# Adjacency-masked multi-head attention with residual add and layer normalisation

A Trainium2 kernel in raw Bass, and a series of changes to it. Each change is traced through the code, then its result is given.

The kernel takes 128 graphs of 128 rows in 32 groups of four; 31 groups run in `Fori` loops and the last is written out after them. The sync engine loads `x_in` and `mask` and stores `y`, TensorE transposes and multiplies, ScalarE rounds operands to `F32R` and computes the exponentials, VectorE forms the low parts, masks scores and normalises, and Pool builds the mask, fills `y` with `x` plus `bv` and scales the probabilities. Each float32 operand of the projections, scores and attention products is split into a high and a low `F32R` part, so that matmuls keep more precision. The three weight matrices are first staged through the four slots of `y` in 18 pieces. Counting semaphores order the engines: most producing instructions increment on completion, and consumers in the groups wait for counts computed from the group index.

## The reference

~~~python
import numpy as np
import jax
import jax.numpy as jnp
def _softmax(x, axis=-1):
    return jax.nn.softmax(x, axis=axis)
def _gelu(x):
    return jax.nn.gelu(x, approximate=True)
def _silu(x):
    return jax.nn.silu(x)
def _sigmoid(x):
    return jax.nn.sigmoid(x)
def _layernorm(x, axis=-1, eps=1e-5):
    m = jnp.mean(x, axis=axis, keepdims=True)
    v = jnp.var(x, axis=axis, keepdims=True)
    return (x - m) / jnp.sqrt(v + eps)
def _scatter_add(tgt, idx, src, axis=0):
    return tgt.at[idx].add(src)
def _segment_sum(src, seg, n):
    return jax.ops.segment_sum(src, seg, n)
kernel_name = 'mk_adj_resnorm_d1_adj_768_e9c01b'
def setup_inputs(seed: int = 0):
    np.random.seed(seed)
    _w = jnp.asarray
    def _rec_inputs():
        import jax
        import jax.numpy as jnp
        _gk = jax.random.key(seed)
        x = -0.0001538 + 1 * jax.random.normal(jax.random.fold_in(_gk, 1), (128, 128, 768), jnp.float32)
        _a = jax.random.bernoulli(jax.random.fold_in(_gk, 2), 0.0625, (128, 128, 128))
        _af = _a.astype(jnp.float32)
        _af = _af * jax.random.uniform(jax.random.fold_in(_gk, 3), (128, 128, 128), jnp.float32, 0.05, 0.999992)
        adj = _af
        return x, adj
    x, adj = _rec_inputs()
    def _L0_gnn_setup():
        import jax, jax.numpy as jnp
        import numpy as np
        B, N, D, H = (8, 1024, 768, 12)
        HD = D // H
        def _split_heads(x):
            b, n, _ = x.shape
            return x.reshape(b, n, H, HD).transpose(0, 2, 1, 3)
        key = jax.random.key(seed)
        ks = jax.random.split(key, 10)
        input_graph = jax.random.normal(ks[0], (B, N, D), dtype=jnp.float32)
        u = jax.random.uniform(ks[1], (B, N, N), dtype=jnp.float32)
        keep = jax.random.uniform(ks[2], (B, N, N)) < 0.15
        adj = jnp.where(keep, u, 0.0)
        s = 1.0 / np.sqrt(D)
        Wq = jax.random.normal(ks[3], (D, D), dtype=jnp.float32) * s
        bq = jnp.zeros((D,), dtype=jnp.float32)
        Wk = jax.random.normal(ks[4], (D, D), dtype=jnp.float32) * s
        bk = jnp.zeros((D,), dtype=jnp.float32)
        Wv = jax.random.normal(ks[5], (D, D), dtype=jnp.float32) * s
        bv = jnp.zeros((D,), dtype=jnp.float32)
        beta = jnp.asarray(0.1, dtype=jnp.float32)
        return {'input_graph': input_graph, 'adj': adj, 'Wq': Wq, 'bq': bq, 'Wk': Wk, 'bk': bk, 'Wv': Wv, 'bv': bv, 'beta': beta}
    _L0_gnn_all = _L0_gnn_setup()
    _L0_gnn_in = {k: v for k, v in _L0_gnn_all.items() if k in ('Wq', 'bq', 'Wk', 'bk', 'Wv', 'bv', 'beta', )}
    del _L0_gnn_all
    return {
        "x": x,
        "adj": adj,
        "L0_gnn_Wq": _L0_gnn_in["Wq"],
        "L0_gnn_bq": _L0_gnn_in["bq"],
        "L0_gnn_Wk": _L0_gnn_in["Wk"],
        "L0_gnn_bk": _L0_gnn_in["bk"],
        "L0_gnn_Wv": _L0_gnn_in["Wv"],
        "L0_gnn_bv": _L0_gnn_in["bv"],
        "L0_gnn_beta": _L0_gnn_in["beta"],
    }
def reference(x, adj, L0_gnn_Wq, L0_gnn_bq, L0_gnn_Wk, L0_gnn_bk, L0_gnn_Wv, L0_gnn_bv, L0_gnn_beta):
    import jax
    import jax.numpy as jnp
    def _L0_gnn_ref(input_graph, adj, Wq, bq, Wk, bk, Wv, bv, beta):
        import jax, jax.numpy as jnp
        import numpy as np
        B, N, D, H = (8, 1024, 768, 12)
        HD = D // H
        def _split_heads(x):
            b, n, _ = x.shape
            return x.reshape(b, n, H, HD).transpose(0, 2, 1, 3)
        q = _split_heads(input_graph @ Wq + bq)
        k = _split_heads(input_graph @ Wk + bk)
        v = _split_heads(input_graph @ Wv + bv)
        scores = jnp.einsum('bhqd,bhkd->bhqk', q, k) / jnp.sqrt(jnp.asarray(HD, input_graph.dtype))
        adj_e = adj[:, None, :, :]
        scores = scores + beta * adj_e
        scores = jnp.where(adj_e > 0, scores, jnp.asarray(-9000000000000000.0, scores.dtype))
        probs = jax.nn.softmax(scores, axis=-1)
        out = jnp.einsum('bhqk,bhkd->bhqd', probs, v)
        return out.transpose(0, 2, 1, 3).reshape(input_graph.shape[0], input_graph.shape[1], D)
    x = _layernorm(x + _L0_gnn_ref(x, adj, L0_gnn_Wq, L0_gnn_bq, L0_gnn_Wk, L0_gnn_bk, L0_gnn_Wv, L0_gnn_bv, L0_gnn_beta), axis=-1)
    return x
_drawn_inputs = setup_inputs
def setup_inputs(seed=0):
    import zlib
    import numpy as np
    out = dict(_drawn_inputs(seed))
    spreads = {'L0_gnn_bq': (0.0, 0.1), 'L0_gnn_bk': (0.0, 0.1), 'L0_gnn_bv': (0.0, 0.1)}
    factors = {}
    for name, (base, spread) in spreads.items():
        noise = np.random.default_rng([zlib.crc32(name.encode()), seed]).standard_normal(out[name].shape)
        drawn = base * np.exp(spread * noise) if base else spread * noise
        out[name] = jnp.asarray(drawn.astype(out[name].dtype))
    for name, factor in factors.items():
        out[name] = (out[name] * factor).astype(out[name].dtype)
    return out
~~~

## The kernel

This version passes the check below.

~~~python
from contextlib import ExitStack
import concourse.bass as bass
from concourse import mybir
F32 = mybir.dt.float32
F32R = mybir.dt.float32r
ACT = mybir.ActivationFunctionType
ALU = mybir.AluOpType
AX = mybir.AxisListType
EPS = 1e-5
MASKED = -9000000000000000.0
def resnorm_attention(nc, x, adj, Wq, bq, Wk, bk, Wv, bv, beta, out):
    B, N, D = x.shape
    P = 128
    assert N == P and D % P == 0
    HD = 64
    HEADS = D // HD
    C = D // P
    PAIRS = HEADS // 2
    GB = 4
    GROUPS = B // GB
    ROWS = GB * N
    VH = D // 2
    SCALE = HD ** -0.5
    Q_AT = [0, 2, 4, 4 + 2 + GB, 4 + 4 + GB, 4 + 6 + GB]
    V1_AT = 6
    X_AT = 2 * PAIRS + GB
    V0_AT = X_AT + 2 * GB
    TILES = V0_AT + GB
    FIRST_TILES = 3 * GB
    HALVES = 2 * PAIRS
    x_g = x.rearrange("(n g) r d -> n r g d", g=GB)
    out_g = out.rearrange("(n g) r d -> n r g d", g=GB)
    adj_g = adj.rearrange("(n g) r k -> n r g k", g=GB)
    ctx = ExitStack()
    with ctx:
        def sb(name, shape, dt=F32):
            return ctx.enter_context(nc.sbuf_tensor(name, shape, dt))
        def sem(name):
            return ctx.enter_context(nc.semaphore(name))
        w_hi = sb("w_hi", [P, C, 3 * D], F32R)
        w_lo = sb("w_lo", [P, C, 3 * D], F32R)
        x_in = sb("x_in", [P, GB, D])
        xT_hi = sb("xT_hi", [P, C, ROWS], F32R)
        xT_lo = sb("xT_lo", [P, C, ROWS], F32R)
        y = sb("y", [P, GB, D])
        v = sb("v", [P, GB, HEADS, 2, HD], F32R)
        q_hi = sb("q_hi", [P, ROWS], F32R)
        q_lo = sb("q_lo", [P, ROWS], F32R)
        k_hi = sb("k_hi", [P, GB, 2, N], F32R)
        k_lo = sb("k_lo", [P, GB, 2, N], F32R)
        probs = sb("probs", [P, 2 * GB, N])
        pT_hi = sb("pT_hi", [P, GB, N], F32R)
        pT_lo = sb("pT_lo", [P, GB, N], F32R)
        mask = sb("mask", [P, GB, N])
        closed = sb("closed", [P, 2, N])
        ident = sb("ident", [P, P])
        bv_all = sb("bv_all", [P, D])
        bq_col = sb("bq_col", [P, PAIRS])
        bk_col = sb("bk_col", [P, PAIRS])
        beta_col = sb("beta_col", [P, 1])
        negmax = sb("negmax", [P, 2 * GB])
        rowsum = sb("rowsum", [P, 2 * GB])
        rinv = sb("rinv", [P, 2 * GB])
        stats = sb("stats", [P, GB, 2, 6])
        moments = sb("moments", [P, GB, 2])
        std = sb("std", [P, GB])
        rstd = sb("rstd", [P, GB])
        eps = sb("eps", [P, 1])
        def bank(name):
            return ctx.enter_context(nc.psum_tensor(name, [P, 512], F32))
        proj_ps = [bank("proj_ps0"), bank("proj_ps1")]
        score_ps = [bank("score_ps0"), bank("score_ps1")]
        pT_ps = [bank("pT_ps0"), bank("pT_ps1")]
        attn_ps = [bank("attn_ps0"), bank("attn_ps1")]
        w_loaded = [sem(f"w_loaded{s}") for s in range(GB)]
        w_rounded = sem("w_rounded")
        w_split = sem("w_split")
        small_loaded = sem("small_loaded")
        x_loaded = sem("x_loaded")
        adj_loaded = sem("adj_loaded")
        ident_zeroed = sem("ident_zeroed")
        ident_ready = sem("ident_ready")
        k_zeroed = sem("k_zeroed")
        bq_scaled = sem("bq_scaled")
        mask_step = sem("mask_step")
        mask_ready = sem("mask_ready")
        proj_ready = sem("proj_ready")
        proj_hi = sem("proj_hi")
        proj_lo = sem("proj_lo")
        scores_ready = sem("scores_ready")
        scores_masked = sem("scores_masked")
        negmax_ready = sem("negmax_ready")
        exp_ready = sem("exp_ready")
        rinv_ready = sem("rinv_ready")
        probs_ready = sem("probs_ready")
        pT_ready = sem("pT_ready")
        pT_rounded = sem("pT_rounded")
        pT_split = sem("pT_split")
        attn_ready = sem("attn_ready")
        y_half = sem("y_half")
        y_added = sem("y_added")
        y_filled = sem("y_filled")
        y_free = sem("y_free")
        stats_done = sem("stats_done")
        var_ready = sem("var_ready")
        std_ready = sem("std_ready")
        rstd_ready = sem("rstd_ready")
        normed = sem("normed")
        waits_passed = sem("waits_passed")
        pieces = [(w, c, at) for w, at in ((Wv, 2 * D), (Wq, 0), (Wk, D)) for c in range(C)]
        def tile_of(i, k):
            return i * TILES + (FIRST_TILES + k)
        def halves(i, hp, half):
            return i * HALVES + (2 * hp + half + 1)
        def wait_alone(engine, semaphore, value):
            engine.wait_ge(semaphore, value)
            engine.sem_inc(waits_passed, 1)
        block = ctx.enter_context(nc.Block())
        @block.sync
        def _(sp):
            def load_x(i):
                sp.dma_start(x_in[:, :, :], x_g[i]).then_inc(x_loaded, 16)
            def load_adj(i):
                sp.dma_start(mask[:, :, :], adj_g[i]).then_inc(adj_loaded, 16)
            def store_y(i):
                wait_alone(sp, normed, i + 1)
                sp.dma_start(out_g[i], y[:, :, :]).then_inc(y_free, 16)
            load_x(0)
            for n, (w, c, _at) in enumerate(pieces):
                if n >= GB:
                    sp.wait_ge(w_split, n - GB + 1)
                sp.dma_start(y[:, n % GB, :], w[c * P:(c + 1) * P, :]).then_inc(w_loaded[n % GB], 16)
                if n == 0:
                    load_adj(0)
            with sp.Fori(0, GROUPS - 1) as i:
                wait_alone(sp, proj_ready, tile_of(i, V0_AT - TILES))
                wait_alone(sp, y_filled, i + 1)
                load_x(i + 1)
                wait_alone(sp, scores_masked, halves(i, PAIRS - 1, 1))
                load_adj(i + 1)
                store_y(i)
            store_y(GROUPS - 1)
            sp.wait_ge(y_free, 16 * (GROUPS + 1))
        @block.gpsimd
        def _(pool):
            def make_mask(i):
                wait_alone(pool, adj_loaded, (i + 1) * 16)
                for r in range(GB // 2):
                    step = i * (3 * GB // 2) + 3 * r
                    part = mask[:, 2 * r:2 * r + 2, :]
                    pool.tensor_scalar(closed[:, :, :], part, 0.0, MASKED, ALU.is_le, ALU.mult).then_inc(mask_step, 1)
                    wait_alone(pool, mask_step, step + 1)
                    pool.tensor_scalar(part, part, beta_col[:, 0:1], None, ALU.mult).then_inc(mask_step, 1)
                    pool.wait_ge(mask_step, step + 2)
                    done = pool.tensor_tensor(part, part, closed[:, :, :], ALU.add)
                    done.then_inc(mask_step, 1)
                    wait_alone(pool, mask_step, step + 3)
                pool.sem_inc(mask_ready, 1)
            def fill_y(i):
                pool.wait_ge(y_free, i * 16 + 16)
                pool.wait_ge(x_loaded, i * 16 + 16)
                for g in range(GB):
                    done = pool.tensor_tensor(y[:, g, :], x_in[:, g, :], bv_all[:, :], ALU.add)
                done.then_inc(y_filled, 1)
            def normalise_probs(i, hp):
                for half in range(2):
                    pool.wait_ge(rinv_ready, halves(i, hp, half))
                    part = probs[:, half * GB:(half + 1) * GB, :]
                    scale = rinv[:, half * GB:(half + 1) * GB].unsqueeze(2).broadcast_to([P, GB, N])
                    pool.tensor_tensor(part, part, scale, ALU.mult).then_inc(probs_ready, 1)
            def group(i, last):
                normalise_probs(i, 0)
                fill_y(i)
                for hp in range(1, PAIRS):
                    normalise_probs(i, hp)
                if not last:
                    make_mask(i + 1)
            pool.dma_start(bv_all[:, :], bv.unsqueeze(0).broadcast_to([P, D])).then_inc(small_loaded, 16)
            pool.dma_start(beta_col[:, :], beta.unsqueeze(0).broadcast_to([P, 1])).then_inc(small_loaded, 16)
            pool.dma_start(bq_col[:, :], bq.rearrange("(n p) -> p n", p=P),
                           allow_slow_non_contiguous=True).then_inc(small_loaded, 16)
            pool.dma_start(bk_col[:, :], bk.rearrange("(n p) -> p n", p=P),
                           allow_slow_non_contiguous=True).then_inc(small_loaded, 16)
            pool.memset(ident[:, :], 0.0).then_inc(ident_zeroed, 1)
            pool.wait_ge(ident_zeroed, 1)
            pool.affine_select(out=ident[:, :], in_=ident[:, :], compare_op=ALU.not_equal, fill=1.0, base=0,
                               pattern=[[-1, P]], channel_multiplier=1).then_inc(ident_ready, 1)
            pool.memset(eps[:, :], EPS)
            pool.memset(k_hi[:, :, :, :].bitcast(F32), 0.0)
            pool.memset(k_lo[:, :, :, :].bitcast(F32), 0.0).then_inc(k_zeroed, 1)
            pool.wait_ge(small_loaded, 64)
            make_mask(0)
            with pool.Fori(0, GROUPS - 1) as i:
                group(i, False)
            group(GROUPS - 1, True)
        @block.tensor
        def _(pe):
            def project(i, k, at, first, n, m):
                t = tile_of(i, k)
                bank = proj_ps[k % 2]
                if m == 0:
                    pe.wait_ge(proj_lo, t - 1)
                for c in range(m, n):
                    hi = w_hi[:, c, at:at + P]
                    pe.matmul(bank[:, :], hi, xT_hi[:, c, :], start=c == 0, stop=False)
                    pe.matmul(bank[:, :], hi, xT_lo[:, c, :], start=False, stop=False)
                    done = pe.matmul(bank[:, :], w_lo[:, c, at:at + P], xT_hi[:, c, :],
                                     start=False, stop=c == C - 1)
                if n == C:
                    done.then_inc(proj_ready, 1)
            def project_v(i, k, g, v_half):
                t = tile_of(i, k)
                bank = proj_ps[k % 2]
                pe.wait_ge(proj_lo, t if k == V0_AT or k == V0_AT - TILES else t - 1)
                cols = slice(2 * D + v_half * VH, 2 * D + (v_half + 1) * VH)
                rows = slice(g * N, (g + 1) * N)
                for c in range(C):
                    pe.matmul(bank[:, :VH], xT_hi[:, c, rows], w_hi[:, c, cols], start=c == 0, stop=False)
                    pe.matmul(bank[:, :VH], xT_hi[:, c, rows], w_lo[:, c, cols], start=False, stop=False)
                    done = pe.matmul(bank[:, :VH], xT_lo[:, c, rows], w_hi[:, c, cols],
                                     start=False, stop=c == C - 1)
                done.then_inc(proj_ready, 1)
            def transpose_x(i, k, g, x_half, wait=True):
                if wait:
                    pe.wait_ge(proj_lo, tile_of(i, k) - 1)
                for j in range(C // 2):
                    c = x_half * (C // 2) + j
                    done = pe.transpose(proj_ps[k % 2][:, j * N:(j + 1) * N], x_in[:, g, c * P:(c + 1) * P],
                                        ident[:, :])
                done.then_inc(proj_ready, 1)
            def scores(i, hp):
                pe.wait_ge(proj_lo, tile_of(i, Q_AT[hp] + 1) + 1)
                for g in range(GB):
                    to = score_ps[g // 2][:, (g % 2) * 2 * N:(g % 2 + 1) * 2 * N]
                    rows = slice(g * N, (g + 1) * N)
                    pe.matmul(to, q_hi[:, rows], k_hi[:, g, :, :], start=True, stop=False)
                    pe.matmul(to, q_hi[:, rows], k_lo[:, g, :, :], start=False, stop=False)
                    done = pe.matmul(to, q_lo[:, rows], k_hi[:, g, :, :], start=False, stop=True)
                    if g % 2 == 1:
                        done.then_inc(scores_ready, 1)
            def transpose_probs(i, hp):
                for half in range(2):
                    pe.wait_ge(probs_ready, halves(i, hp, half))
                    for j in range(GB):
                        done = pe.transpose(pT_ps[half][:, j * N:(j + 1) * N], probs[:, half * GB + j, :],
                                            ident[:, :])
                    done.then_inc(pT_ready, 1)
            def attend(i, hp, half):
                pe.wait_ge(pT_split, halves(i, hp, half))
                if hp > 0:
                    pe.wait_ge(y_added, halves(i, hp - 1, half))
                for j in range(GB):
                    g, h = 2 * half + j // 2, 2 * hp + j % 2
                    to = attn_ps[half][:, j * 2 * HD:(j + 1) * 2 * HD]
                    pe.matmul(to, pT_hi[:, j, :], v[:, g, h, :, :], start=True, stop=False)
                    done = pe.matmul(to, pT_lo[:, j, :], v[:, g, h, :, :], start=False, stop=True)
                done.then_inc(attn_ready, 1)
            def group(i, last):
                for hp in range(PAIRS):
                    k = Q_AT[hp]
                    if hp == PAIRS // 2:
                        for g in range(GB):
                            project_v(i, V1_AT + g, g, 1)
                    project(i, k, hp * P, True, C // 2, 0)
                    if hp >= 2:
                        transpose_probs(i, hp - 2)
                    project(i, k, hp * P, True, C, C // 2)
                    if hp >= 1:
                        scores(i, hp - 1)
                    if hp >= 2:
                        attend(i, hp - 2, 0)
                    project(i, k + 1, D + hp * P, True, C, 0)
                    if hp >= 2:
                        attend(i, hp - 2, 1)
                if last:
                    transpose_probs(i, PAIRS - 2)
                    scores(i, PAIRS - 1)
                    attend(i, PAIRS - 2, 0)
                    attend(i, PAIRS - 2, 1)
                    transpose_probs(i, PAIRS - 1)
                    attend(i, PAIRS - 1, 0)
                    attend(i, PAIRS - 1, 1)
                    return
                pe.wait_ge(x_loaded, i * 16 + 32)
                between = [lambda: transpose_probs(i, PAIRS - 2), lambda: scores(i, PAIRS - 1),
                           lambda: attend(i, PAIRS - 2, 0), lambda: attend(i, PAIRS - 2, 1)]
                for g in range(GB):
                    transpose_x(i, X_AT + 2 * g, g, 0)
                    transpose_x(i, X_AT + 2 * g + 1, g, 1)
                    between[g]()
                project_v(i, V0_AT, 0, 0)
                project_v(i, V0_AT + 1, 1, 0)
                transpose_probs(i, PAIRS - 1)
                project_v(i, V0_AT + 2, 2, 0)
                attend(i, PAIRS - 1, 0)
                project_v(i, V0_AT + 3, 3, 0)
                attend(i, PAIRS - 1, 1)
            pe.wait_ge(x_loaded, 16)
            pe.wait_ge(ident_ready, 1)
            for g in range(GB):
                for x_half in range(2):
                    k = X_AT + 2 * g + x_half - TILES
                    transpose_x(0, k, g, x_half, wait=g > 0)
            pe.wait_ge(w_split, C)
            for g in range(GB):
                project_v(0, V0_AT + g - TILES, g, 0)
            pe.wait_ge(w_split, 3 * C)
            with pe.Fori(0, GROUPS - 1) as i:
                group(i, False)
            group(GROUPS - 1, True)
        @block.scalar
        def _(act):
            def q_rounded(i, hp):
                t = tile_of(i, Q_AT[hp])
                act.wait_ge(proj_ready, t + 1)
                if hp > 0:
                    act.wait_ge(scores_ready, halves(i, hp - 1, 1))
                act.activation(q_hi[:, :], proj_ps[Q_AT[hp] % 2][:, :], ACT.Identity,
                               bias=bq_col[:, hp:hp + 1]).then_inc(proj_hi, 1)
            def k_rounded(i, hp):
                k = Q_AT[hp] + 1
                act.wait_ge(proj_ready, tile_of(i, k) + 1)
                for h in range(2):
                    part = slice(h * HD, (h + 1) * HD)
                    done = act.activation(k_hi[part, :, h, :],
                                          proj_ps[k % 2][part, :].rearrange("p (g n) -> p g n", g=GB),
                                          ACT.Identity, bias=bk_col[part, hp:hp + 1])
                done.then_inc(proj_hi, 1)
            def v_rounded(i, k, g, v_half):
                act.wait_ge(proj_ready, tile_of(i, k) + 1)
                heads = slice(v_half * HEADS // 2, (v_half + 1) * HEADS // 2)
                act.activation(v[:, g, heads, 0, :], proj_ps[k % 2][:, :VH].rearrange("p (h d) -> p h d", d=HD),
                               ACT.Copy).then_inc(proj_hi, 1)
            def x_rounded(i, k, g, x_half):
                act.wait_ge(proj_ready, tile_of(i, k) + 1)
                chunks = slice(x_half * C // 2, (x_half + 1) * C // 2)
                act.activation(xT_hi[:, chunks, g * N:(g + 1) * N],
                               proj_ps[k % 2][:, :C // 2 * N].rearrange("p (c n) -> p c n", n=N),
                               ACT.Copy).then_inc(proj_hi, 1)
            def pT_hi_of(i, hp, half):
                act.wait_ge(pT_ready, halves(i, hp, half))
                if half == 1:
                    act.wait_ge(attn_ready, halves(i, hp, 0))
                act.activation(pT_hi[:, :, :], pT_ps[half][:, :].rearrange("p (j n) -> p j n", n=N),
                               ACT.Copy).then_inc(pT_rounded, 1)
            def exps(i, hp):
                for half in range(2):
                    act.wait_ge(negmax_ready, halves(i, hp, half))
                    for j in range(half * GB, (half + 1) * GB):
                        done = act.activation(probs[:, j, :], probs[:, j, :], ACT.Exp, bias=negmax[:, j:j + 1],
                                              accum_out=rowsum[:, j:j + 1])
                    done.then_inc(exp_ready, 1)
            def stds(i):
                act.wait_ge(var_ready, i + 1)
                act.activation(std[:, :], moments[:, :, 1], ACT.Sqrt, bias=eps[:, 0:1]).then_inc(std_ready, 1)
            def group(i, last):
                for hp in range(PAIRS):
                    if hp == PAIRS // 2:
                        for g in range(GB):
                            v_rounded(i, V1_AT + g, g, 1)
                    if hp >= 2:
                        pT_hi_of(i, hp - 2, 0)
                    q_rounded(i, hp)
                    if hp >= 2:
                        pT_hi_of(i, hp - 2, 1)
                    if hp >= 1:
                        exps(i, hp - 1)
                    k_rounded(i, hp)
                if last:
                    pT_hi_of(i, PAIRS - 2, 0)
                    pT_hi_of(i, PAIRS - 2, 1)
                    exps(i, PAIRS - 1)
                    pT_hi_of(i, PAIRS - 1, 0)
                    pT_hi_of(i, PAIRS - 1, 1)
                    stds(i)
                    return
                for g in range(GB):
                    x_rounded(i, X_AT + 2 * g, g, 0)
                    x_rounded(i, X_AT + 2 * g + 1, g, 1)
                    if g == 0:
                        pT_hi_of(i, PAIRS - 2, 0)
                pT_hi_of(i, PAIRS - 2, 1)
                exps(i, PAIRS - 1)
                v_rounded(i, V0_AT, 0, 0)
                v_rounded(i, V0_AT + 1, 1, 0)
                pT_hi_of(i, PAIRS - 1, 0)
                v_rounded(i, V0_AT + 2, 2, 0)
                pT_hi_of(i, PAIRS - 1, 1)
                v_rounded(i, V0_AT + 3, 3, 0)
                stds(i)
            for g in range(GB):
                for x_half in range(2):
                    x_rounded(0, X_AT + 2 * g + x_half - TILES, g, x_half)
            for n, (_w, c, at) in enumerate(pieces):
                act.wait_ge(w_loaded[n % GB], 16 * (n // GB + 1))
                act.activation(w_hi[:, c, at:at + D], y[:, n % GB, :], ACT.Copy,
                               scale=SCALE if at == 0 else 1.0).then_inc(w_rounded, 1)
            act.wait_ge(bq_scaled, 1)
            act.wait_ge(k_zeroed, 1)
            for g in range(GB):
                v_rounded(0, V0_AT + g - TILES, g, 0)
            with act.Fori(0, GROUPS - 1) as i:
                group(i, False)
            group(GROUPS - 1, True)
        @block.vector
        def _(dve):
            def q_split(i, hp):
                t = tile_of(i, Q_AT[hp])
                dve.wait_ge(proj_hi, t + 1)
                dve.scalar_tensor_tensor(q_lo[:, :], proj_ps[Q_AT[hp] % 2][:, :], bq_col[:, hp:hp + 1],
                                         q_hi[:, :].bitcast(F32), ALU.add, ALU.subtract).then_inc(proj_lo, 1)
            def k_split(i, hp):
                k = Q_AT[hp] + 1
                dve.wait_ge(proj_hi, tile_of(i, k) + 1)
                for h in range(2):
                    part = slice(h * HD, (h + 1) * HD)
                    done = dve.scalar_tensor_tensor(k_lo[part, :, h, :],
                                                    proj_ps[k % 2][part, :].rearrange("p (g n) -> p g n", g=GB),
                                                    bk_col[part, hp:hp + 1], k_hi[part, :, h, :].bitcast(F32),
                                                    ALU.add, ALU.subtract)
                done.then_inc(proj_lo, 1)
            def v_split(i, k, g, v_half):
                dve.wait_ge(proj_hi, tile_of(i, k) + 1)
                heads = slice(v_half * HEADS // 2, (v_half + 1) * HEADS // 2)
                dve.tensor_tensor(v[:, g, heads, 1, :], proj_ps[k % 2][:, :VH].rearrange("p (h d) -> p h d", d=HD),
                                  v[:, g, heads, 0, :].bitcast(F32), ALU.subtract).then_inc(proj_lo, 1)
            def x_split(i, k, g, x_half):
                dve.wait_ge(proj_hi, tile_of(i, k) + 1)
                chunks = slice(x_half * C // 2, (x_half + 1) * C // 2)
                rows = slice(g * N, (g + 1) * N)
                dve.tensor_tensor(xT_lo[:, chunks, rows],
                                  proj_ps[k % 2][:, :C // 2 * N].rearrange("p (c n) -> p c n", n=N),
                                  xT_hi[:, chunks, rows].bitcast(F32), ALU.subtract).then_inc(proj_lo, 1)
            def pT_lo_of(i, hp, half):
                dve.wait_ge(pT_rounded, halves(i, hp, half))
                dve.tensor_tensor(pT_lo[:, :, :], pT_ps[half][:, :].rearrange("p (j n) -> p j n", n=N),
                                  pT_hi[:, :, :].bitcast(F32), ALU.subtract).then_inc(pT_split, 1)
            def mask_scores(i, hp):
                if hp == 0:
                    dve.wait_ge(mask_ready, i + 1)
                for half in range(2):
                    dve.wait_ge(scores_ready, halves(i, hp, half))
                    part = probs[:, half * GB:(half + 1) * GB, :]
                    of_graph = mask[:, 2 * half:2 * half + 2, :].unsqueeze(2).broadcast_to([P, 2, 2, N])
                    dve.tensor_tensor(part.rearrange("p (g h) n -> p g h n", h=2),
                                      score_ps[half][:, :].rearrange("p (g h n) -> p g h n", h=2, n=N),
                                      of_graph, ALU.add).then_inc(scores_masked, 1)
                    dve.wait_ge(scores_masked, halves(i, hp, half))
                    dve.tensor_reduce(negmax[:, half * GB:(half + 1) * GB], part, AX.X, ALU.max,
                                      negate=True).then_inc(negmax_ready, 1)
            def invert_sums(i, hp, half):
                dve.wait_ge(exp_ready, halves(i, hp, half))
                part = slice(half * GB, (half + 1) * GB)
                dve.reciprocal(rinv[:, part], rowsum[:, part]).then_inc(rinv_ready, 1)
            def add_to_y(i, hp, half):
                if hp == 0 and half == 0:
                    dve.wait_ge(y_filled, i + 1)
                dve.wait_ge(attn_ready, halves(i, hp, half))
                to = y[:, 2 * half:2 * half + 2, hp * P:(hp + 1) * P].rearrange("p g (h d) -> p g h d", h=2)
                parts = attn_ps[half][:, :].rearrange("p (g h s d) -> p s g h d", g=2, h=2, s=2)
                dve.tensor_tensor(to, parts[:, 0], to, ALU.add).then_inc(y_half, 1)
                dve.wait_ge(y_half, halves(i, hp, half))
                dve.tensor_tensor(to, parts[:, 1], to, ALU.add).then_inc(y_added, 1)
            def y_stats(i, half):
                dve.wait_ge(y_added, halves(i, PAIRS - 1, half))
                for g in (2 * half, 2 * half + 1):
                    for s in range(2):
                        done = dve.bn_stats(stats[:, g, s, :], y[:, g, s * (D // 2):(s + 1) * (D // 2)])
                done.then_inc(stats_done, 1)
            def layernorm(i):
                wait_alone(dve, stats_done, 2 * i + 2)
                for g in range(GB):
                    done = dve.bn_aggr(moments[:, g, :], stats[:, g, :, :].rearrange("p s k -> p (s k)"))
                done.then_inc(var_ready, 1)
                dve.wait_ge(std_ready, i + 1)
                dve.reciprocal(rstd[:, :], std[:, :]).then_inc(rstd_ready, 1)
                dve.wait_ge(rstd_ready, i + 1)
                for g in range(GB):
                    done = dve.tensor_scalar(y[:, g, :], y[:, g, :], moments[:, g, 0:1], rstd[:, g:g + 1],
                                             ALU.subtract, ALU.mult)
                done.then_inc(normed, 1)
            def group(i, last):
                for hp in range(PAIRS):
                    if hp == PAIRS // 2:
                        for g in range(GB):
                            v_split(i, V1_AT + g, g, 1)
                    if hp >= 2:
                        pT_lo_of(i, hp - 2, 0)
                    if hp >= 1:
                        mask_scores(i, hp - 1)
                    q_split(i, hp)
                    if hp >= 2:
                        pT_lo_of(i, hp - 2, 1)
                        add_to_y(i, hp - 2, 0)
                    if hp >= 1:
                        invert_sums(i, hp - 1, 0)
                        invert_sums(i, hp - 1, 1)
                    k_split(i, hp)
                    if hp >= 2:
                        add_to_y(i, hp - 2, 1)
                if last:
                    pT_lo_of(i, PAIRS - 2, 0)
                    mask_scores(i, PAIRS - 1)
                    pT_lo_of(i, PAIRS - 2, 1)
                    add_to_y(i, PAIRS - 2, 0)
                    add_to_y(i, PAIRS - 2, 1)
                    invert_sums(i, PAIRS - 1, 0)
                    invert_sums(i, PAIRS - 1, 1)
                    pT_lo_of(i, PAIRS - 1, 0)
                    pT_lo_of(i, PAIRS - 1, 1)
                    add_to_y(i, PAIRS - 1, 0)
                    y_stats(i, 0)
                    add_to_y(i, PAIRS - 1, 1)
                    y_stats(i, 1)
                    layernorm(i)
                    return
                for g in range(GB):
                    x_split(i, X_AT + 2 * g, g, 0)
                    x_split(i, X_AT + 2 * g + 1, g, 1)
                    if g == 0:
                        pT_lo_of(i, PAIRS - 2, 0)
                pT_lo_of(i, PAIRS - 2, 1)
                mask_scores(i, PAIRS - 1)
                add_to_y(i, PAIRS - 2, 0)
                add_to_y(i, PAIRS - 2, 1)
                v_split(i, V0_AT, 0, 0)
                invert_sums(i, PAIRS - 1, 0)
                invert_sums(i, PAIRS - 1, 1)
                v_split(i, V0_AT + 1, 1, 0)
                pT_lo_of(i, PAIRS - 1, 0)
                v_split(i, V0_AT + 2, 2, 0)
                pT_lo_of(i, PAIRS - 1, 1)
                add_to_y(i, PAIRS - 1, 0)
                y_stats(i, 0)
                v_split(i, V0_AT + 3, 3, 0)
                add_to_y(i, PAIRS - 1, 1)
                y_stats(i, 1)
                layernorm(i)
            for g in range(GB):
                for x_half in range(2):
                    x_split(0, X_AT + 2 * g + x_half - TILES, g, x_half)
            dve.wait_ge(small_loaded, 64)
            dve.tensor_scalar(bq_col[:, :], bq_col[:, :], SCALE, None, ALU.mult).then_inc(bq_scaled, 1)
            dve.wait_ge(bq_scaled, 1)
            for n, (_w, c, at) in enumerate(pieces):
                dve.wait_ge(w_rounded, n + 1)
                dve.scalar_tensor_tensor(w_lo[:, c, at:at + D], y[:, n % GB, :], SCALE if at == 0 else 1.0,
                                         w_hi[:, c, at:at + D].bitcast(F32), ALU.mult,
                                         ALU.subtract).then_inc(w_split, 1)
            dve.wait_ge(w_split, len(pieces))
            dve.sem_inc(y_free, 16)
            for g in range(GB):
                v_split(0, V0_AT + g - TILES, g, 0)
            with dve.Fori(0, GROUPS - 1) as i:
                group(i, False)
            group(GROUPS - 1, True)
_INS = ["x", "adj", "L0_gnn_Wq", "L0_gnn_bq", "L0_gnn_Wk", "L0_gnn_bk", "L0_gnn_Wv", "L0_gnn_bv", "L0_gnn_beta"]
def kernel(**inputs):
    import numpy as _np
    import concourse.bacc as _bacc
    from concourse import mybir as _mybir
    from concourse.bass_utils import run_bass_kernel_spmd as _run
    nc = _bacc.Bacc("TRN2", target_bir_lowering=False, num_devices=1)
    arrays, args = {}, []
    for name in _INS:
        a = _np.ascontiguousarray(inputs[name])
        if a.ndim == 0:
            a = a.reshape(1)
        arrays[f"in_{name}_dram"] = a
        args.append(nc.dram_tensor(f"in_{name}_dram", a.shape, _mybir.dt.from_np(a.dtype), kind="ExternalInput").ap())
    args.append(nc.dram_tensor("out_0_dram", inputs["x"].shape, _mybir.dt.from_np(_np.dtype("float32")),
                               kind="ExternalOutput").ap())
    resnorm_attention(nc, *args)
    r = _run(nc, [arrays], core_ids=[0])
    return r.results[0]["out_0_dram"]
~~~

## The check

Each version is built for the chip and then run in the instruction-level simulator with its race detector on. The run must end, and the outputs must be finite and agree with the reference within bounds. A version can fail by a data race (a PSUM bank conflict among them), a semaphore race, a deadlock, NaN or inf, wrong values, a read of memory that it has not written, or a refusal by the build. The simulator fills memory that was never written with NaN and refuses most reads of bytes that still belong to an earlier tile.

## Change 1, to the kernel above

~~~diff
--- before.py
+++ after.py
@@ -106,15 +106,11 @@
         std_ready = sem("std_ready")
         rstd_ready = sem("rstd_ready")
         normed = sem("normed")
-        waits_passed = sem("waits_passed")
         pieces = [(w, c, at) for w, at in ((Wv, 2 * D), (Wq, 0), (Wk, D)) for c in range(C)]
         def tile_of(i, k):
             return i * TILES + (FIRST_TILES + k)
         def halves(i, hp, half):
             return i * HALVES + (2 * hp + half + 1)
-        def wait_alone(engine, semaphore, value):
-            engine.wait_ge(semaphore, value)
-            engine.sem_inc(waits_passed, 1)
         block = ctx.enter_context(nc.Block())
         @block.sync
         def _(sp):
@@ -123,7 +119,7 @@
             def load_adj(i):
                 sp.dma_start(mask[:, :, :], adj_g[i]).then_inc(adj_loaded, 16)
             def store_y(i):
-                wait_alone(sp, normed, i + 1)
+                sp.wait_ge(normed, i + 1)
                 sp.dma_start(out_g[i], y[:, :, :]).then_inc(y_free, 16)
             load_x(0)
             for n, (w, c, _at) in enumerate(pieces):
@@ -133,10 +129,10 @@
                 if n == 0:
                     load_adj(0)
             with sp.Fori(0, GROUPS - 1) as i:
-                wait_alone(sp, proj_ready, tile_of(i, V0_AT - TILES))
-                wait_alone(sp, y_filled, i + 1)
+                sp.wait_ge(proj_ready, tile_of(i, V0_AT - TILES))
+                sp.wait_ge(y_filled, i + 1)
                 load_x(i + 1)
-                wait_alone(sp, scores_masked, halves(i, PAIRS - 1, 1))
+                sp.wait_ge(scores_masked, halves(i, PAIRS - 1, 1))
                 load_adj(i + 1)
                 store_y(i)
             store_y(GROUPS - 1)
@@ -144,17 +140,17 @@
         @block.gpsimd
         def _(pool):
             def make_mask(i):
-                wait_alone(pool, adj_loaded, (i + 1) * 16)
+                pool.wait_ge(adj_loaded, (i + 1) * 16)
                 for r in range(GB // 2):
                     step = i * (3 * GB // 2) + 3 * r
                     part = mask[:, 2 * r:2 * r + 2, :]
                     pool.tensor_scalar(closed[:, :, :], part, 0.0, MASKED, ALU.is_le, ALU.mult).then_inc(mask_step, 1)
-                    wait_alone(pool, mask_step, step + 1)
+                    pool.wait_ge(mask_step, step + 1)
                     pool.tensor_scalar(part, part, beta_col[:, 0:1], None, ALU.mult).then_inc(mask_step, 1)
                     pool.wait_ge(mask_step, step + 2)
                     done = pool.tensor_tensor(part, part, closed[:, :, :], ALU.add)
                     done.then_inc(mask_step, 1)
-                    wait_alone(pool, mask_step, step + 3)
+                    pool.wait_ge(mask_step, step + 3)
                 pool.sem_inc(mask_ready, 1)
             def fill_y(i):
                 pool.wait_ge(y_free, i * 16 + 16)
@@ -186,8 +182,8 @@
             pool.affine_select(out=ident[:, :], in_=ident[:, :], compare_op=ALU.not_equal, fill=1.0, base=0,
                                pattern=[[-1, P]], channel_multiplier=1).then_inc(ident_ready, 1)
             pool.memset(eps[:, :], EPS)
-            pool.memset(k_hi[:, :, :, :].bitcast(F32), 0.0)
-            pool.memset(k_lo[:, :, :, :].bitcast(F32), 0.0).then_inc(k_zeroed, 1)
+            pool.memset(k_hi[:, :, :, :], 0.0)
+            pool.memset(k_lo[:, :, :, :], 0.0).then_inc(k_zeroed, 1)
             pool.wait_ge(small_loaded, 64)
             make_mask(0)
             with pool.Fori(0, GROUPS - 1) as i:
@@ -468,7 +464,7 @@
                         done = dve.bn_stats(stats[:, g, s, :], y[:, g, s * (D // 2):(s + 1) * (D // 2)])
                 done.then_inc(stats_done, 1)
             def layernorm(i):
-                wait_alone(dve, stats_done, 2 * i + 2)
+                dve.wait_ge(stats_done, 2 * i + 2)
                 for g in range(GB):
                     done = dve.bn_aggr(moments[:, g, :], stats[:, g, :, :].rearrange("p s k -> p (s k)"))
                 done.then_inc(var_ready, 1)
~~~

The change deletes `wait_alone` and `waits_passed`, turns every call into a plain `wait_ge`, and drops `.bitcast(F32)` from the memsets of `k_hi` and `k_lo`. Two things are to be checked: whether each `wait_ge` still holds back the instruction it guards when another wait or a `sem_inc` stands next to it, and whether `pool.memset` may write zeros to an `F32R` buffer directly.

`waits_passed` was raised by `wait_alone` and named in no `wait_ge`, so no instruction depended on it. On the sync engine the waits for `proj_ready` at 28i + 8 and for `y_filled` at i + 1 still stand in its stream ahead of the DMA of `load_x(i + 1)`. In `make_mask` each of the two passes raises `mask_step` three times and waits for `step + 1`, `step + 2` and `step + 3`, and `pool.sem_inc(mask_ready, 1)` follows the last wait. The guards keep their places and counts.

`k_hi` and `k_lo` are declared with `F32R`. Without the view as `F32`, `pool.memset(k_hi[:, :, :, :], 0.0)` gives MEMSET a float32r output. MEMSET fills its output with a constant, and float32r is not a dtype that it can write; that the constant is zero does not matter. The other writers of `F32R` buffers, such as `act.activation`, are different instructions.

The build therefore stops in Pool's block at the memset of `k_hi`. The next line, for `k_lo`, has the same fault and comes second.

Verdict: the build refuses it.

Result: the version was refused by the build.

~~~text
AssertionError: memset: ap has dtype dt.float32r, which MEMSET cannot write (the compiler back end fails NEFF generation with NCC_IXCG864, an ISA check); memset a float32 bitcast of the access pattern instead, ap.bitcast(dt.float32), which fills it with the constant's float32 bits (a float32r matmul truncates the low 12 mantissa bits of whatever the tile holds)
  line 569, in kernel: resnorm_attention(nc, *args)
  line 140, in resnorm_attention: @block.gpsimd
  line 185, in _: pool.memset(k_hi[:, :, :, :], 0.0)
~~~

## Change 2, to the kernel above

~~~diff
--- before.py
+++ after.py
@@ -186,8 +186,8 @@
             pool.affine_select(out=ident[:, :], in_=ident[:, :], compare_op=ALU.not_equal, fill=1.0, base=0,
                                pattern=[[-1, P]], channel_multiplier=1).then_inc(ident_ready, 1)
             pool.memset(eps[:, :], EPS)
-            pool.memset(k_hi[:, :, :, :].bitcast(F32), 0.0)
-            pool.memset(k_lo[:, :, :, :].bitcast(F32), 0.0).then_inc(k_zeroed, 1)
+            pool.memset(k_hi[:, :, :, :], 0.0)
+            pool.memset(k_lo[:, :, :, :], 0.0).then_inc(k_zeroed, 1)
             pool.wait_ge(small_loaded, 64)
             make_mask(0)
             with pool.Fori(0, GROUPS - 1) as i:
~~~

The change drops `.bitcast(F32)` from the two Pool memsets, so that `k_hi` and `k_lo` are zeroed as `F32R`. Two things are to be checked: whether the build accepts `pool.memset` with an `F32R` output, and whether the halves of `k_hi` and `k_lo` that `k_rounded` and `k_split` never write hold exact zeros when `scores` reads them.

`k_hi = sb("k_hi", [P, GB, 2, N], F32R)` fixes the dtype of the buffer, and `k_lo` is declared alike. After the diff the access pattern passed to `pool.memset` keeps that dtype. MEMSET stores a constant into its output, and float32r is outside the dtypes it can write. ScalarE and VectorE do write `F32R` buffers, but through `activation`, `scalar_tensor_tensor` and `tensor_tensor`, which compute a result and are other instructions. The build stops at `pool.memset(k_hi[:, :, :, :], 0.0)`; the `k_lo` line below it carries the same fault and is met second.

`k_rounded` and `k_split` write head 0 on partitions 0–63 and head 1 on partitions 64–127. The other two quarters, partitions 64–127 of head 0 and 0–63 of head 1, keep what the memset left. Zero is all clear bits, and `act.wait_ge(k_zeroed, 1)` stands before ScalarE's groups, so contents and order raise no objection. They are never reached, because no program comes out of the build.

Verdict: the build refuses it.

Result: the version was refused by the build.

~~~text
AssertionError: memset: ap has dtype dt.float32r, which MEMSET cannot write (the compiler back end fails NEFF generation with NCC_IXCG864, an ISA check); memset a float32 bitcast of the access pattern instead, ap.bitcast(dt.float32), which fills it with the constant's float32 bits (a float32r matmul truncates the low 12 mantissa bits of whatever the tile holds)
  line 573, in kernel: resnorm_attention(nc, *args)
  line 144, in resnorm_attention: @block.gpsimd
  line 189, in _: pool.memset(k_hi[:, :, :, :], 0.0)
~~~

## Change 3, to the kernel above

~~~diff
--- before.py
+++ after.py
@@ -106,15 +106,11 @@
         std_ready = sem("std_ready")
         rstd_ready = sem("rstd_ready")
         normed = sem("normed")
-        waits_passed = sem("waits_passed")
         pieces = [(w, c, at) for w, at in ((Wv, 2 * D), (Wq, 0), (Wk, D)) for c in range(C)]
         def tile_of(i, k):
             return i * TILES + (FIRST_TILES + k)
         def halves(i, hp, half):
             return i * HALVES + (2 * hp + half + 1)
-        def wait_alone(engine, semaphore, value):
-            engine.wait_ge(semaphore, value)
-            engine.sem_inc(waits_passed, 1)
         block = ctx.enter_context(nc.Block())
         @block.sync
         def _(sp):
@@ -123,7 +119,7 @@
             def load_adj(i):
                 sp.dma_start(mask[:, :, :], adj_g[i]).then_inc(adj_loaded, 16)
             def store_y(i):
-                wait_alone(sp, normed, i + 1)
+                sp.wait_ge(normed, i + 1)
                 sp.dma_start(out_g[i], y[:, :, :]).then_inc(y_free, 16)
             load_x(0)
             for n, (w, c, _at) in enumerate(pieces):
@@ -133,10 +129,10 @@
                 if n == 0:
                     load_adj(0)
             with sp.Fori(0, GROUPS - 1) as i:
-                wait_alone(sp, proj_ready, tile_of(i, V0_AT - TILES))
-                wait_alone(sp, y_filled, i + 1)
+                sp.wait_ge(proj_ready, tile_of(i, V0_AT - TILES))
+                sp.wait_ge(y_filled, i + 1)
                 load_x(i + 1)
-                wait_alone(sp, scores_masked, halves(i, PAIRS - 1, 1))
+                sp.wait_ge(scores_masked, halves(i, PAIRS - 1, 1))
                 load_adj(i + 1)
                 store_y(i)
             store_y(GROUPS - 1)
@@ -144,17 +140,17 @@
         @block.gpsimd
         def _(pool):
             def make_mask(i):
-                wait_alone(pool, adj_loaded, (i + 1) * 16)
+                pool.wait_ge(adj_loaded, (i + 1) * 16)
                 for r in range(GB // 2):
                     step = i * (3 * GB // 2) + 3 * r
                     part = mask[:, 2 * r:2 * r + 2, :]
                     pool.tensor_scalar(closed[:, :, :], part, 0.0, MASKED, ALU.is_le, ALU.mult).then_inc(mask_step, 1)
-                    wait_alone(pool, mask_step, step + 1)
+                    pool.wait_ge(mask_step, step + 1)
                     pool.tensor_scalar(part, part, beta_col[:, 0:1], None, ALU.mult).then_inc(mask_step, 1)
                     pool.wait_ge(mask_step, step + 2)
                     done = pool.tensor_tensor(part, part, closed[:, :, :], ALU.add)
                     done.then_inc(mask_step, 1)
-                    wait_alone(pool, mask_step, step + 3)
+                    pool.wait_ge(mask_step, step + 3)
                 pool.sem_inc(mask_ready, 1)
             def fill_y(i):
                 pool.wait_ge(y_free, i * 16 + 16)
@@ -177,17 +173,15 @@
                     make_mask(i + 1)
             pool.dma_start(bv_all[:, :], bv.unsqueeze(0).broadcast_to([P, D])).then_inc(small_loaded, 16)
             pool.dma_start(beta_col[:, :], beta.unsqueeze(0).broadcast_to([P, 1])).then_inc(small_loaded, 16)
-            pool.dma_start(bq_col[:, :], bq.rearrange("(n p) -> p n", p=P),
-                           allow_slow_non_contiguous=True).then_inc(small_loaded, 16)
-            pool.dma_start(bk_col[:, :], bk.rearrange("(n p) -> p n", p=P),
-                           allow_slow_non_contiguous=True).then_inc(small_loaded, 16)
+            pool.dma_start(bq_col[:, :], bq.rearrange("(n p) -> p n", p=P)).then_inc(small_loaded, 16)
+            pool.dma_start(bk_col[:, :], bk.rearrange("(n p) -> p n", p=P)).then_inc(small_loaded, 16)
             pool.memset(ident[:, :], 0.0).then_inc(ident_zeroed, 1)
             pool.wait_ge(ident_zeroed, 1)
             pool.affine_select(out=ident[:, :], in_=ident[:, :], compare_op=ALU.not_equal, fill=1.0, base=0,
                                pattern=[[-1, P]], channel_multiplier=1).then_inc(ident_ready, 1)
             pool.memset(eps[:, :], EPS)
-            pool.memset(k_hi[:, :, :, :].bitcast(F32), 0.0)
-            pool.memset(k_lo[:, :, :, :].bitcast(F32), 0.0).then_inc(k_zeroed, 1)
+            pool.memset(k_hi[:, :, :, :], 0.0)
+            pool.memset(k_lo[:, :, :, :], 0.0).then_inc(k_zeroed, 1)
             pool.wait_ge(small_loaded, 64)
             make_mask(0)
             with pool.Fori(0, GROUPS - 1) as i:
@@ -468,7 +462,7 @@
                         done = dve.bn_stats(stats[:, g, s, :], y[:, g, s * (D // 2):(s + 1) * (D // 2)])
                 done.then_inc(stats_done, 1)
             def layernorm(i):
-                wait_alone(dve, stats_done, 2 * i + 2)
+                dve.wait_ge(stats_done, 2 * i + 2)
                 for g in range(GB):
                     done = dve.bn_aggr(moments[:, g, :], stats[:, g, :, :].rearrange("p s k -> p (s k)"))
                 done.then_inc(var_ready, 1)
@@ -547,7 +541,6 @@
                 dve.scalar_tensor_tensor(w_lo[:, c, at:at + D], y[:, n % GB, :], SCALE if at == 0 else 1.0,
                                          w_hi[:, c, at:at + D].bitcast(F32), ALU.mult,
                                          ALU.subtract).then_inc(w_split, 1)
-            dve.wait_ge(w_split, len(pieces))
             dve.sem_inc(y_free, 16)
             for g in range(GB):
                 v_split(0, V0_AT + g - TILES, g, 0)
~~~

The change makes every `wait_alone` a plain `wait_ge`, drops `allow_slow_non_contiguous=True` from two loads and `.bitcast(F32)` from two memsets, and deletes the wait on `w_split` before `dve.sem_inc(y_free, 16)`. Two things are to be checked: whether the build accepts the strided loads and `F32R` memsets as now written, and whether `fill_y` writes `y` only after the last weight split has read it.

The source `bq.rearrange("(n p) -> p n", p=P)` has a last dimension of 6 elements, each 128 elements from the next. A strided last dimension costs one descriptor per element, and in raw Bass, as here, the DMA builder rejects it unless it is explicitly allowed, which here was done by the argument that this diff takes away. In Pool's body the helpers are only defined; the instructions begin with the loads of `bv_all` and `beta_col`, and `bq_col` is third. The build stops there.

The diff has a second fault. `pool.memset(k_hi[:, :, :, :], 0.0)` now names an `F32R` output, which MEMSET cannot write. It stands after all four loads, so the strided load is met first.

`fill_y(0)` follows `normalise_probs(0, 0)`, which waits for `rinv_ready` to reach 2. That count descends from `scores(0, 0)`, behind `pe.wait_ge(w_split, 3 * C)`, and 3 × 6 = 18 covers every piece. The deleted VectorE wait was therefore not the only guard of `y`, but the refused load ends the build.

Verdict: the build refuses it.

Result: the version was refused by the build.

~~~text
ValueError: Your last dimension for in_L0_gnn_bq_dram ap.ap=[[1, 128], [128, 6]] isn't contiguous! This results in O(n) DMAs for 1 element each. Fix or silence with `dma_start(..., allow_slow_non_contiguous=True)` or `with nc.allow_non_contiguous_dma(reason=...)`, which add [1, 1] padding
  line 566, in kernel: resnorm_attention(nc, *args)
  line 140, in resnorm_attention: @block.gpsimd
  line 176, in _: pool.dma_start(bq_col[:, :], bq.rearrange("(n p) -> p n", p=P)).then_inc(small_loaded, 16)
~~~

## Change 4, to the kernel above

~~~diff
--- before.py
+++ after.py
@@ -106,15 +106,11 @@
         std_ready = sem("std_ready")
         rstd_ready = sem("rstd_ready")
         normed = sem("normed")
-        waits_passed = sem("waits_passed")
         pieces = [(w, c, at) for w, at in ((Wv, 2 * D), (Wq, 0), (Wk, D)) for c in range(C)]
         def tile_of(i, k):
             return i * TILES + (FIRST_TILES + k)
         def halves(i, hp, half):
             return i * HALVES + (2 * hp + half + 1)
-        def wait_alone(engine, semaphore, value):
-            engine.wait_ge(semaphore, value)
-            engine.sem_inc(waits_passed, 1)
         block = ctx.enter_context(nc.Block())
         @block.sync
         def _(sp):
@@ -123,7 +119,7 @@
             def load_adj(i):
                 sp.dma_start(mask[:, :, :], adj_g[i]).then_inc(adj_loaded, 16)
             def store_y(i):
-                wait_alone(sp, normed, i + 1)
+                sp.wait_ge(normed, i + 1)
                 sp.dma_start(out_g[i], y[:, :, :]).then_inc(y_free, 16)
             load_x(0)
             for n, (w, c, _at) in enumerate(pieces):
@@ -133,10 +129,10 @@
                 if n == 0:
                     load_adj(0)
             with sp.Fori(0, GROUPS - 1) as i:
-                wait_alone(sp, proj_ready, tile_of(i, V0_AT - TILES))
-                wait_alone(sp, y_filled, i + 1)
+                sp.wait_ge(proj_ready, tile_of(i, V0_AT - TILES))
+                sp.wait_ge(y_filled, i + 1)
                 load_x(i + 1)
-                wait_alone(sp, scores_masked, halves(i, PAIRS - 1, 1))
+                sp.wait_ge(scores_masked, halves(i, PAIRS - 1, 1))
                 load_adj(i + 1)
                 store_y(i)
             store_y(GROUPS - 1)
@@ -144,17 +140,17 @@
         @block.gpsimd
         def _(pool):
             def make_mask(i):
-                wait_alone(pool, adj_loaded, (i + 1) * 16)
+                pool.wait_ge(adj_loaded, (i + 1) * 16)
                 for r in range(GB // 2):
                     step = i * (3 * GB // 2) + 3 * r
                     part = mask[:, 2 * r:2 * r + 2, :]
                     pool.tensor_scalar(closed[:, :, :], part, 0.0, MASKED, ALU.is_le, ALU.mult).then_inc(mask_step, 1)
-                    wait_alone(pool, mask_step, step + 1)
+                    pool.wait_ge(mask_step, step + 1)
                     pool.tensor_scalar(part, part, beta_col[:, 0:1], None, ALU.mult).then_inc(mask_step, 1)
                     pool.wait_ge(mask_step, step + 2)
                     done = pool.tensor_tensor(part, part, closed[:, :, :], ALU.add)
                     done.then_inc(mask_step, 1)
-                    wait_alone(pool, mask_step, step + 3)
+                    pool.wait_ge(mask_step, step + 3)
                 pool.sem_inc(mask_ready, 1)
             def fill_y(i):
                 pool.wait_ge(y_free, i * 16 + 16)
@@ -468,7 +464,7 @@
                         done = dve.bn_stats(stats[:, g, s, :], y[:, g, s * (D // 2):(s + 1) * (D // 2)])
                 done.then_inc(stats_done, 1)
             def layernorm(i):
-                wait_alone(dve, stats_done, 2 * i + 2)
+                dve.wait_ge(stats_done, 2 * i + 2)
                 for g in range(GB):
                     done = dve.bn_aggr(moments[:, g, :], stats[:, g, :, :].rearrange("p s k -> p (s k)"))
                 done.then_inc(var_ready, 1)
@@ -547,7 +543,6 @@
                 dve.scalar_tensor_tensor(w_lo[:, c, at:at + D], y[:, n % GB, :], SCALE if at == 0 else 1.0,
                                          w_hi[:, c, at:at + D].bitcast(F32), ALU.mult,
                                          ALU.subtract).then_inc(w_split, 1)
-            dve.wait_ge(w_split, len(pieces))
             dve.sem_inc(y_free, 16)
             for g in range(GB):
                 v_split(0, V0_AT + g - TILES, g, 0)
~~~

The change makes every `wait_alone` a plain `wait_ge`, removes `waits_passed`, and deletes `dve.wait_ge(w_split, len(pieces))` before `dve.sem_inc(y_free, 16)`. Two things are to be checked: whether `fill_y` overwrites `y` only after the last `scalar_tensor_tensor` over `pieces` has read it, and whether the successive waits before `load_x(i + 1)` and in `make_mask` each take effect without the `sem_inc` after them.

`pieces` has 18 entries, and each `scalar_tensor_tensor` over them reads a slot of `y` and raises `w_split` on completion. `dve.sem_inc(y_free, 16)` now directly follows the last one. The page "PSUM — Partial Sum Buffer" of the Trainium skill says that a sequencer-only increment can fire while an engine instruction is in flight, so `y_free` at 16 alone does not prove that the last split has read `y`. But `fill_y(0)` stands in Pool's stream after `normalise_probs(0, 0)`, which waits for `rinv_ready` at 1 and 2. Those counts come through `exps` and `mask_scores` from `scores(0, 0)`, which TensorE issues only after `pe.wait_ge(w_split, 3 * C)`, 18 completed splits. All of these reads precede the first write of `fill_y`.

The sync engine waits for `proj_ready` at 28i + 8 and `y_filled` at i + 1, both ahead of `load_x(i + 1)`, covering both readers of `x_in`: the transposes and `fill_y`. In `make_mask` three increments per pass meet waits for `step + 1` to `step + 3`. No wait names `waits_passed`, so losing its increments removes no order.

Verdict: it passes the check.

Result: the version passed the check.

## Change 5, on top of change 4

~~~diff
--- before.py
+++ after.py
@@ -182,8 +182,8 @@
             pool.affine_select(out=ident[:, :], in_=ident[:, :], compare_op=ALU.not_equal, fill=1.0, base=0,
                                pattern=[[-1, P]], channel_multiplier=1).then_inc(ident_ready, 1)
             pool.memset(eps[:, :], EPS)
-            pool.memset(k_hi[:, :, :, :].bitcast(F32), 0.0)
-            pool.memset(k_lo[:, :, :, :].bitcast(F32), 0.0).then_inc(k_zeroed, 1)
+            pool.memset(k_hi[:, :, :, :], 0.0)
+            pool.memset(k_lo[:, :, :, :], 0.0).then_inc(k_zeroed, 1)
             pool.wait_ge(small_loaded, 64)
             make_mask(0)
             with pool.Fori(0, GROUPS - 1) as i:
~~~

The change drops `.bitcast(F32)` from the two Pool memsets that zero `k_hi` and `k_lo`, so each is written as `F32R`. Two things are to be checked: whether `k_zeroed` still orders both memsets before the first write of `k_rounded`, and whether `pool.memset` is permitted on an `F32R` output by the build.

Only the second memset carries `.then_inc(k_zeroed, 1)`. By the "GPSIMD Engine Reference" page of the Trainium skill, each of the eight cores takes up an instruction after finishing its share of the one before, and an instruction completes when all eight are done. One increment thus says that every core has finished its share of both `k_hi` and `k_lo`. `act.wait_ge(k_zeroed, 1)` stands before ScalarE's loop, so `k_rounded` comes later, and `k_split` waits for the `proj_hi` that `k_rounded` raises. The ordering holds.

Both buffers are created with `F32R`, and the diff passes them to `pool.memset` in that dtype. MEMSET fills its output with a constant, and float32r is not a dtype it can write, zero or not. `act.activation` and the VectorE subtracts do store into `F32R`, but as arithmetic instructions.

Pool's block is therefore refused at `pool.memset(k_hi[:, :, :, :], 0.0)`. The `k_lo` line has the same output dtype and would be met next.

Verdict: the build refuses it.

Result: the version was refused by the build.

~~~text
AssertionError: memset: ap has dtype dt.float32r, which MEMSET cannot write (the compiler back end fails NEFF generation with NCC_IXCG864, an ISA check); memset a float32 bitcast of the access pattern instead, ap.bitcast(dt.float32), which fills it with the constant's float32 bits (a float32r matmul truncates the low 12 mantissa bits of whatever the tile holds)
  line 568, in kernel: resnorm_attention(nc, *args)
  line 140, in resnorm_attention: @block.gpsimd
  line 185, in _: pool.memset(k_hi[:, :, :, :], 0.0)
~~~
